# Rework of the kernel's tail: order of the last hidden block and the last two down halves, their PSUM banks and low-half split, and the row-statistics hand-off

A Trainium2 kernel in raw Bass, reviewed for correctness before it was run.

## The reference

~~~python
import numpy as np
import jax
import jax.numpy as jnp
def _softmax(x, axis=-1):
    return jax.nn.softmax(x, axis=axis)
def _gelu(x):
    return jax.nn.gelu(x, approximate=True)
def _silu(x):
    return jax.nn.silu(x)
def _sigmoid(x):
    return jax.nn.sigmoid(x)
def _layernorm(x, axis=-1, eps=1e-05):
    m = jnp.mean(x, axis=axis, keepdims=True)
    v = jnp.var(x, axis=axis, keepdims=True)
    return (x - m) / jnp.sqrt(v + eps)
def _scatter_add(tgt, idx, src, axis=0):
    return tgt.at[idx].add(src)
def _segment_sum(src, seg, n):
    return jax.ops.segment_sum(src, seg, n)
kernel_name = 'mk_prb_d1_jaxref_r4_0c5936'
def setup_inputs(seed: int=0):
    np.random.seed(seed)
    _w = jnp.asarray
    def _L0_attn_setup():
        import jax, jax.numpy as jnp
        import numpy as np
        HIDDEN = 512
        KEY = 512
        EPS = 1e-05
        key = jax.random.key(seed)
        k1, k2, k3 = jax.random.split(key, 3)
        B, S = (4, 512)
        x = jax.random.normal(k1, (B, S, HIDDEN), dtype=jnp.float32)
        bq = 1.0 / np.sqrt(HIDDEN)
        qkv = jax.random.uniform(k2, (HIDDEN, KEY * 3), minval=-bq, maxval=bq, dtype=jnp.float32)
        bo = 1.0 / np.sqrt(KEY)
        o_proj = jax.random.uniform(k3, (KEY, HIDDEN), minval=-bo, maxval=bo, dtype=jnp.float32)
        gamma = jnp.ones((HIDDEN,), dtype=jnp.float32)
        beta = jnp.zeros((HIDDEN,), dtype=jnp.float32)
        return {'x': x, 'qkv': qkv, 'o_proj': o_proj, 'gamma': gamma, 'beta': beta}
    _L0_attn_in = _L0_attn_setup()
    def _L0_ffn_setup():
        import jax, jax.numpy as jnp
        import numpy as np
        def _sparsify_2to4(h):
            B, S, I = h.shape
            g = h.reshape(B, S, I // 4, 4)
            a = jnp.abs(g)
            _, idx = jax.lax.top_k(a, 2)
            pos = jnp.arange(4)
            mask = (pos == idx[..., 0:1]) | (pos == idx[..., 1:2])
            return (g * mask.astype(g.dtype)).reshape(B, S, I)
        key = jax.random.key(seed)
        k1, k2, k3, k4 = jax.random.split(key, 4)
        B, S, H, I = (4, 512, 512, 2048)
        x = jax.random.normal(k1, (B, S, H), dtype=jnp.float32)
        w_gate = jax.random.normal(k2, (H, I), dtype=jnp.float32) / np.sqrt(H)
        w_up = jax.random.normal(k3, (H, I), dtype=jnp.float32) / np.sqrt(H)
        w_down = jax.random.normal(k4, (I, H), dtype=jnp.float32) / np.sqrt(I)
        return {'x': x, 'w_gate': w_gate, 'w_up': w_up, 'w_down': w_down}
    _L0_ffn_in = _L0_ffn_setup()
    _d = {'L0_attn_x': _L0_attn_in['x'], 'L0_attn_qkv': _L0_attn_in['qkv'], 'L0_attn_o_proj': _L0_attn_in['o_proj'], 'L0_attn_gamma': _L0_attn_in['gamma'], 'L0_attn_beta': _L0_attn_in['beta'], 'L0_ffn_w_gate': _L0_ffn_in['w_gate'], 'L0_ffn_w_up': _L0_ffn_in['w_up'], 'L0_ffn_w_down': _L0_ffn_in['w_down']}
    _x0 = _d['L0_attn_x']
    _d['L0_attn_x'] = jax.random.normal(jax.random.fold_in(jax.random.key(seed), 1), (1, 2048, 512), dtype=_x0.dtype)
    del _x0
    return _d
def reference(L0_attn_x, L0_attn_qkv, L0_attn_o_proj, L0_attn_gamma, L0_attn_beta, L0_ffn_w_gate, L0_ffn_w_up, L0_ffn_w_down):
    def _L0_attn_ref(x, qkv, o_proj, gamma, beta):
        import jax, jax.numpy as jnp
        import numpy as np
        HIDDEN = 512
        KEY = 512
        EPS = 1e-05
        residual = x
        mu = jnp.mean(x, axis=-1, keepdims=True)
        var = jnp.mean((x - mu) ** 2, axis=-1, keepdims=True)
        x_norm = (x - mu) / jnp.sqrt(var + EPS) * gamma + beta
        q = x_norm @ qkv[:, :KEY]
        k = x_norm @ qkv[:, KEY:2 * KEY]
        v = x_norm @ qkv[:, 2 * KEY:]
        scale = 1.0 / jnp.sqrt(jnp.float32(KEY))
        scores = jnp.einsum('bsk,btk->bst', q, k) * scale
        S_len = x.shape[1]
        causal = jnp.tril(jnp.ones((S_len, S_len), dtype=bool))
        scores = jnp.where(causal[None], scores, -jnp.inf)
        attn = jax.nn.softmax(scores, axis=-1)
        out = attn @ v
        out = out @ o_proj
        return out + residual
    def _L0_ffn_ref(x, w_gate, w_up, w_down):
        import jax, jax.numpy as jnp
        import numpy as np
        def _sparsify_2to4(h):
            B, S, I = h.shape
            g = h.reshape(B, S, I // 4, 4)
            a = jnp.abs(g)
            _, idx = jax.lax.top_k(a, 2)
            pos = jnp.arange(4)
            mask = (pos == idx[..., 0:1]) | (pos == idx[..., 1:2])
            return (g * mask.astype(g.dtype)).reshape(B, S, I)
        h = jax.nn.silu(jnp.einsum('bsh,hi->bsi', x, w_gate)) * jnp.einsum('bsh,hi->bsi', x, w_up)
        h_sparse = _sparsify_2to4(h)
        return jnp.einsum('bsi,ih->bsh', h_sparse, w_down)
    x = L0_attn_x
    xn = _layernorm(x, axis=-1)
    x = x + _L0_attn_ref(xn, L0_attn_qkv, L0_attn_o_proj, L0_attn_gamma, L0_attn_beta) + _L0_ffn_ref(xn, L0_ffn_w_gate, L0_ffn_w_up, L0_ffn_w_down)
    return x
_drawn_inputs = setup_inputs
def setup_inputs(seed=0):
    import zlib
    import numpy as np
    out = dict(_drawn_inputs(seed))
    spreads = {'L0_attn_gamma': (1.0, 0.6), 'L0_attn_beta': (0.0, 0.526)}
    factors = {'L0_attn_qkv': 3.124, 'L0_attn_o_proj': 2.993}
    for name, (base, spread) in spreads.items():
        noise = np.random.default_rng([zlib.crc32(name.encode()), seed]).standard_normal(out[name].shape)
        drawn = base * np.exp(spread * noise) if base else spread * noise
        out[name] = jnp.asarray(drawn.astype(out[name].dtype))
    for name, factor in factors.items():
        out[name] = (out[name] * factor).astype(out[name].dtype)
    return out
~~~

## The kernel before

This version passed the check below.

Parts that the change does not touch are left out, as marked.

~~~python
import concourse.bass as bass
from concourse import mybir
from contextlib import ExitStack
ALU = mybir.AluOpType
ACT = mybir.ActivationFunctionType
AX = mybir.AxisListType
F32 = mybir.dt.float32
F32R = mybir.dt.float32r
BF16 = mybir.dt.bfloat16
P = 128
W = 512
EPS = 1e-5
MASKED = -3.0e38
A11, A12, A22, S3, S1, S2, S4 = range(7)
B11, B21, B22, T1, T2, T3, T4 = range(7)
NOP = 7
def attention_ffn(nc, x, x_t, qkv_t, o_proj, gamma, beta, w_units, w_down, out):
    _, S, D = x.shape
    KT = D // P
    NT = S // P
    NCH = S // W
    TC = W // P
    G = 4
    NJ = w_down.shape[0] // (G * P)
    SCALE = float(D) ** -0.5
# ... lines 26 to 33 left out
    row_stats_dram = nc.dram_tensor("row_stats", (NCH, 4, TC, P), F32, kind="Internal").ap()
    xn_dram = nc.dram_tensor("xn_t", (NCH, KT, P, W), F32, kind="Internal").ap()
    resid_dram = nc.dram_tensor("resid", (NT, P, D), F32, kind="Internal").ap()
    NQ = 2 * NJ
    NWU = NQ * 4
    NDU = NJ * 2
    NU = NWU + NDU
    wop_dram = nc.dram_tensor("w_operands", (NWU, P, 2 * NOP * P), F32, kind="Internal").ap()
    dwop_dram = nc.dram_tensor("down_operands", (NJ, 2, P, 2 * 2 * D), F32, kind="Internal").ap()
# ... lines 43 to 92 left out
    RUNS = ((0, 24), (24, NU))
# ... lines 94 to 114 left out
    HEAD = 2
# ... lines 116 to 132 left out
    PROD_RING, TURN_RING, PT_RING, STAGES = 4, 3, 2, 4
    with ExitStack() as ctx:
        def sem(name):
            return ctx.enter_context(nc.semaphore(name))
        KB = 1024
# ... lines 138 to 140 left out
        bank = [ctx.enter_context(nc.psum_tensor(f"bank{b}", [P, W], F32)) for b in range(8)]
# ... lines 142 to 204 left out
        affine_loaded = sem("affine_loaded")
        xw_loaded, xt_loaded = sem("xw_loaded"), [sem(f"xt_loaded{c}") for c in range(NCH)]
        row_stat_stored, spread_loaded = sem("row_stat_stored"), sem("spread_loaded")
        xn_stored = [sem(f"xn_stored{c}") for c in range(NCH)]
        w_loaded = [[sem(f"{m}_loaded{k}") for k in range(KT)] for m in ("wq", "wk", "wv", "wo")]
        w_hi_ready = [sem(f"{m}_hi_ready") for m in ("wq", "wk", "wv", "wo")]
        w_ready = [sem(f"{m}_ready") for m in ("wq", "wk", "wv", "wo")]
        wv_early_ready = sem("wv_early_ready")
        resid_stored = sem("resid_stored")
        rows_loaded = [sem("rows_loaded0"), sem("rows_loaded1")]
        consts_ready, pool_step = sem("consts_ready"), sem("pool_step")
        stats_ready, rstd_ready, rstd2_ready, scale_ready = sem("stats_ready"), sem("rstd_ready"), sem("rstd2_ready"), sem("scale_ready")
        rows_wide_ready, rows_turned, rows_copied = sem("rows_wide_ready"), sem("rows_turned"), sem("rows_copied")
        xn_ready, xh_scaled, xh_affine, xh_hi_ready, xh_ready = (sem(n) for n in ("xn_ready", "xh_scaled", "xh_affine", "xh_hi_ready", "xh_ready"))
        turn_full, turn_hi, turn_free = sem("turn_full"), sem("turn_hi"), sem("turn_free")
        prod_full, prod_hi, prod_free = sem("prod_full"), sem("prod_hi"), sem("prod_free")
        vec_step = sem("vec_step")
        max_ready, exp_ready, group_attended, rows_ready = sem("max_ready"), sem("exp_ready"), sem("group_attended"), sem("rows_ready")
        unit_loaded, unit_stored = [sem(f"unit_loaded{s}") for s in range(STAGES)], [sem(f"unit_stored{s}") for s in range(STAGES)]
        unit_step, unit_summed, unit_hi, unit_lo = sem("unit_step"), sem("unit_summed"), sem("unit_hi"), sem("unit_lo")
        X_loaded = [sem(f"X_loaded{o}") for o in (0, 1, 2)] + [sem("X_loaded_b12")]
        X_summed, X_hi_ready, X_ready = sem("X_summed"), sem("X_hi_ready"), sem("X_ready")
        wset_loaded = [sem("wset0_loaded"), sem("wset1_loaded")]
        dw_loaded, acc_loaded, out_stored = sem("dw_loaded"), sem("acc_loaded"), sem("out_stored")
        full = [sem("gate_full"), sem("up_full")]
# ... lines 230 to 234 left out
        PICK = 11
        X_ORDER = (B11, B21, T2, T3, T1, B22, T4)
        F_P1, F_P2, F_P6, F_P7, F_P5, F_P3, F_P4, FILLS = 1, 2, 3, 4, 5, 6, 7, 7
        N_Q = 2 * NQ
        ND = N_Q
# ... lines 240 to 259 left out
        def b_tile(n, r):
            return hid_b[(2 * n + r) % 8]
        def unit_of(d, r):
            n = 2 * (d // 2) + r // 2
            return a_tile(n, r % 2) if d % 2 == 0 else b_tile(n, r % 2)
        down_half = [*range(ND - 2), ND - 1, ND - 2]
        def mag_at(i):
            return mag if i < ND - 2 else last_mag[i - (ND - 2)]
        def hs_hi_at(i):
            return hs_hi if i < ND - 2 else last_hi[i - (ND - 2)]
        def hs_lo_at(i):
            return hs_lo if i < ND - 2 else last_lo[i - (ND - 2)]
        def a_free(n):
            return G * (2 * ((n - 3) // 2) + 1) if n >= 3 else 0
        def b_free(n):
            return G * (2 * ((n - 4) // 2) + 2) if n >= 4 else 0
        @block.sync
        def _(sp):
            for k in range(KT):
                for m in (0, 1):
                    sp.dma_start(w_raw(m, k), qkv_tiles[m, k]).then_inc(w_loaded[m][k], 16)
            sp.dma_start(xw[:], x_chunks[0]).then_inc(xw_loaded, 16)
            sp.dma_start(gamma_t[:], gamma).then_inc(affine_loaded, 16)
            sp.dma_start(beta_t[:], beta).then_inc(affine_loaded, 16)
            for k in range(KT):
# ... lines 285 to 294 left out
            def load_unit(u):
                s = u % STAGES
                if u == 0:
                    sp.wait_ge(prod_full, prod_no["qk_weight", 0, KT - 1] + 1)
                    sp.wait_ge(rows_turned, 4)
                if u == RUNS[1][0]:
                    sp.wait_ge(prod_full, prod_no["z", NCH - 1, KT - 1] + 1)
# ... lines 302 to 308 left out
            def store_unit(u):
                s = u % STAGES
                sp.wait_ge(unit_lo, u + 1)
                if is_down(u):
                    dst = dwop_dram[(u - NWU) // 2, (u - NWU) % 2].rearrange("p (h x) -> p h x", h=2)
                    sp.dma_start(dst[:, 0, :], stage_of(d_hi, u)[:].bitcast(F32).rearrange("p r d -> p (r d)")).then_inc(unit_stored[s], 16)
                    sp.dma_start(dst[:, 1, :], stage_of(d_lo, u)[:].bitcast(F32).rearrange("p r d -> p (r d)")).then_inc(unit_stored[s], 16)
                else:
                    dst = wop_dram[u].rearrange("p (h x) -> p h x", h=2)
                    sp.dma_start(dst[:, 0, :], stage_of(u_hi, u)[:].bitcast(F32).rearrange("p o i -> p (o i)")).then_inc(unit_stored[s], 16)
                    sp.dma_start(dst[:, 1, :], stage_of(u_lo, u)[:].bitcast(F32).rearrange("p o i -> p (o i)")).then_inc(unit_stored[s], 16)
            def load_X(p, o, k0, c):
# ... lines 321 to 375 left out
        def _(pool):
# ... lines 377 to 390 left out
            for kind, n, k in steps:
# ... lines 392 to 402 left out
                elif kind == "split" and pool_splits(n, k):
                    pool.wait_ge(w_hi_ready[n], k + 1)
                    nc.gpsimd.tensor_tensor(turned[n][1][:, k, :], w_raw(n, k), turned[n][0][:, k, :].bitcast(F32),
                                            ALU.subtract).then_inc(wv_early_ready, 1)
                elif kind == "unit":
                    if in_run(n, k) and not is_down(n):
                        s, t = n % STAGES, stage_of(u_raw, n)
                        pool.wait_ge(unit_loaded[s], 16 * (n // STAGES + 1))
                        nc.gpsimd.tensor_tensor(t[:, S1, :], t[:, S3, :], t[:, A22, :], ALU.add).then_inc(unit_step, 1)
                        pool.wait_ge(unit_step, 3 * n + 1)
                        nc.gpsimd.tensor_tensor(t[:, S2, :], t[:, S1, :], t[:, A11, :], ALU.subtract).then_inc(unit_step, 1)
                        nc.gpsimd.tensor_tensor(t[:, S3, :], t[:, A11, :], t[:, S3, :], ALU.subtract).then_inc(unit_step, 1)
                        pool.wait_ge(unit_step, 3 * n + 3)
                        nc.gpsimd.tensor_tensor(t[:, S4, :], t[:, A12, :], t[:, S2, :], ALU.subtract).then_inc(unit_summed, 1)
                    u = n - 1
                    if in_run(u, k):
                        pool.wait_ge(unit_hi, u + 1)
                        if is_down(u):
                            nc.gpsimd.tensor_tensor(stage_of(d_lo, u)[:], stage_of(d_raw, u)[:], stage_of(d_hi, u)[:].bitcast(F32),
                                                    ALU.subtract).then_inc(unit_lo, 1)
                        else:
                            nc.gpsimd.tensor_tensor(stage_of(u_lo, u)[:], stage_of(u_raw, u)[:], stage_of(u_hi, u)[:].bitcast(F32),
                                                    ALU.subtract).then_inc(unit_lo, 1)
            for d in range(ND):
                for r in range(G):
                    pool.wait_ge(hs_hi_ready, G * d + r + 1)
                    nc.gpsimd.tensor_tensor(hs_lo_at(d)[r][:], unit_of(down_half[d], r)[:], hs_hi_at(d)[:, r, :].bitcast(F32),
                                            ALU.subtract).then_inc(hs_ready, 1)
        @block.tensor
        def _(pe):
            def three(dst, pairs, **flags):
                for n, ((l_hi, l_lo), (r_hi, r_lo)) in enumerate(pairs):
                    pe.matmul(dst, l_hi, r_hi, start=(n == 0 and flags.get("first", True)), stop=False)
                    pe.matmul(dst, l_hi, r_lo, start=False, stop=False)
                    last = pe.matmul(dst, l_lo, r_hi, start=False, stop=(n == len(pairs) - 1 and flags.get("last", True)))
                return last
# ... lines 439 to 448 left out
            def turn_rows(n):
                no = turn_no["row_turn", n]
                if no >= TURN_RING:
                    pe.wait_ge(turn_free, no - TURN_RING + 1)
                pe.wait_ge(xn_ready, 2)
                pe.wait_ge(scale_ready, n + 1)
                pe.transpose(turn_bank[no % TURN_RING][0:4 * TC, 0:P], row_stat[:, n, :, :, :].rearrange("p v t o -> p (v t o)"),
                             ident[:]).then_inc(turn_full, 1)
            def turn_probs(n, g):
                no = turn_no["probs", n, g]
                dst_bank = turn_bank[no % TURN_RING]
                if no >= TURN_RING:
                    pe.wait_ge(turn_free, no - TURN_RING + 1)
                for b, t in enumerate(key_tiles(n)[g]):
                    last = pe.transpose(dst_bank[:, b * P:(b + 1) * P], raw[:, n % 2, t * P:(t + 1) * P], ident[:])
                last.then_inc(turn_full, 1)
            def attend_group(n, g):
                keys, slot = key_tiles(n)[g], group_no[n, g] % PT_RING
                pe.wait_ge(turn_free, turn_no["probs", n, g] + 1)
                three(o_bank[:], [((pT_hi[:, slot, b * P:(b + 1) * P], pT_lo[:, slot, b * P:(b + 1) * P]),
                                   (v_hi[g][:, b, :], v_lo[g][:, b, :])) for b, t in enumerate(keys)],
                      first=(g == 0), last=(g == len(key_tiles(n)) - 1)).then_inc(group_attended, 1)
            pe.wait_ge(consts_ready, 2)
            for kind, n, k in steps:
# ... lines 473 to 533 left out
            def block_product(m, n, w_op, x_op, dst, first):
                for kt in range(2):
# ... lines 536 to 539 left out
                    last = pe.matmul(dst[:], u[:, 1, :], x_hi, start=False, stop=(kt == 1), skip_group_check=True)
                last.then_inc(full[m], 1)
            def gate_up(n):
                X, Y, Z = bank[0:2], bank[2:4], bank[4:6]
# ... lines 544 to 549 left out
                if n:
                    pe.wait_ge(silu_ready, 4 * (n - 1) + 3)
                block_product(0, n, A11, B11, X[0], True)
                if n:
                    pe.wait_ge(hid_ready, 4 * (n - 1) + 3)
                block_product(1, n, A11, B11, X[1], True)
                X_wait(1)
                for m in range(2):
                    if n:
                        pe.wait_ge(summed[m], 3 * (n - 1) + 1)
                    block_product(m, n, A12, B21, Y[m], True)
                X_wait(2)
# ... lines 562 to 565 left out
                for m in range(2):
                    if n:
                        pe.wait_ge(summed[m], 3 * (n - 1) + 3)
                    block_product(m, n, S3, T3, Z[m], True)
                X_wait(4)
                for m in range(2):
                    pe.wait_ge(kept[m], 3 * n + 2)
                    block_product(m, n, S1, T1, X[m], False)
                X_wait(5)
                for m in range(2):
                    pe.wait_ge(kept[m], 3 * n + 3)
                    block_product(m, n, S4, B22, X[m], False)
                X_wait(6)
                for m in range(2):
                    pe.wait_ge(summed[m], 3 * n + 2)
                    block_product(m, n, A22, T4, Z[m], False)
            def down(d):
                if d % 2 == 0:
                    pe.wait_ge(dw_loaded, 32 * (d // 2 + 1))
                for t in range(TC):
                    no = TC * d + t
                    if no >= 2:
                        pe.wait_ge(added, no - 1)
                    for r in range(G):
                        if t == 0:
                            pe.wait_ge(hs_ready, G * d + r + 1)
                        dst = bank[6 + no % 2][:]
                        s_hi, s_lo = hs_hi_at(d)[:, r, t * P:(t + 1) * P], hs_lo_at(d)[r][:, t * P:(t + 1) * P]
                        d_h, d_l = dw[:, r // 2, 0, r % 2, :], dw[:, r // 2, 1, r % 2, :]
                        pe.matmul(dst, s_hi, d_h, start=(r == 0), stop=False)
                        pe.matmul(dst, s_hi, d_l, start=False, stop=False)
                        last = pe.matmul(dst, s_lo, d_h, start=False, stop=(r == G - 1))
                    last.then_inc(down_full, 1)
            for n in range(N_Q + 2):
                if n < N_Q:
                    gate_up(n)
                if n == 1:
                    pe.wait_ge(rows_ready, NT)
                if n >= 2:
                    down(n - 2)
        @block.scalar
        def _(act):
# ... lines 608 to 619 left out
            def X_loads():
# ... lines 621 to 623 left out
                for o, k0, c in ((B11, 0, 0), (T3, 0, 1), (B22, 2, 1), (B21, 2, 0)):
                    act.dma_start(X_raw[o][:], xn_dram[c, k0:k0 + 2].rearrange("k p w -> p k w")).then_inc(X_loaded[3 if o == T3 else o], 16)
            def X_halves(p):
                for i, o in enumerate(X_ORDER):
# ... lines 628 to 631 left out
                    if p:
                        act.wait_ge(full[1], FILLS * (NQ - 1) + i + 1)
                    nc.scalar.copy(X_hi[o][:], X_raw[o][:]).then_inc(X_hi_ready, 1)
            affines = 0
            exp_done = set()
            for kind, n, k in steps:
# ... lines 638 to 651 left out
                elif kind in ("qk_weight", "vo_weight", "z", "v"):
# ... lines 653 to 657 left out
                    if (kind, n, k) == ("v", NCH - 1, 0):
                        act.wait_ge(xn_ready, 2 * NCH)
                    nc.scalar.copy(dst[:, k, :], prod_bank[no % PROD_RING][:]).then_inc(prod_hi, 1)
                elif kind == "unit" and in_run(n - 1, k):
                    u = n - 1
                    if is_down(u):
                        act.wait_ge(unit_loaded[u % STAGES], 16 * (u // STAGES + 1))
                        nc.scalar.copy(stage_of(d_hi, u)[:], stage_of(d_raw, u)[:]).then_inc(unit_hi, 1)
                    else:
                        act.wait_ge(unit_summed, u + 1)
                        nc.scalar.copy(stage_of(u_hi, u)[:], stage_of(u_raw, u)[:]).then_inc(unit_hi, 1)
                elif kind == "xw_load":
                    act.wait_ge(stats_ready, n)
                    act.dma_start(xw[:], x_chunks[n]).then_inc(xw_loaded, 16)
                elif kind == "row_store":
                    act.wait_ge(rows_copied, n)
                    act.dma_start(row_stats_dram[n].rearrange("v t p -> (v t) p"), rows_turned_t[0:4 * TC, :]).then_inc(row_stat_stored, 16)
                elif kind == "row_spread":
                    act.wait_ge(row_stat_stored, 16 * n)
                    if n == 2:
                        act.wait_ge(xn_ready, 2 * n)
                    if n == NCH - 1:
                        for s in range(STAGES):
                            act.wait_ge(unit_stored[s], 32 * ((RUNS[0][1] - 1 - s) // STAGES + 1))
                    act.dma_start(spread[n][:], row_stats_dram[n].rearrange("v t p -> v (t p)").partition_broadcast(P)).then_inc(spread_loaded, 16)
                elif kind == "xt_load":
                    act.wait_ge(stats_ready, NCH)
                    for h in range(2):
# ... lines 686 to 711 left out
            X_halves(0)
            def snapshot(m, n, fill, src, dst, wait_hid, wait_hs):
                act.wait_ge(full[m], FILLS * n + fill)
                if wait_hid:
                    act.wait_ge(hid_ready, wait_hid)
                if wait_hs:
                    act.wait_ge(hs_ready, wait_hs)
                nc.scalar.copy(dst[:], src[:]).then_inc(kept[m], 1)
            def magnitude(i, r):
                nc.scalar.activation(mag_at(i)[:, r, :], unit_of(down_half[i], r)[:], ACT.Abs).then_inc(mag_ready, 1)
            def kept_hi(i):
                for r in range(G):
                    act.wait_ge(picked, G * i + r + 1)
                    nc.scalar.copy(hs_hi_at(i)[:, r, :], unit_of(down_half[i], r)[:]).then_inc(hs_hi_ready, 1)
            def last_silu(n):
                act.wait_ge(summed[0], 3 * n + 3)
                nc.scalar.activation(g_sum[1][:], g_sum[1][:], ACT.Silu).then_inc(silu_ready, 1)
            for n in range(N_Q):
                i = n - 2
                if i >= 0:
                    act.wait_ge(down_full, TC * i)
                    for r in range(G):
                        if r % 2 == 0:
                            act.wait_ge(hid_ready, 4 * (2 * (i // 2) + r // 2 + 1))
                        magnitude(i, r)
                snapshot(0, n, F_P1, bank[0], g_sum[0], 4 * (n - 1) + 1 if n else 0, 0)
                snapshot(1, n, F_P1, bank[1], a_tile(n, 0), 0, a_free(n))
                act.wait_ge(summed[0], 3 * n + 1)
                nc.scalar.activation(g_sum[0][:], g_sum[0][:], ACT.Silu).then_inc(silu_ready, 1)
                snapshot(0, n, F_P6, bank[0], g_sum[1], 4 * (n - 1) + 4 if n else 0, 0)
                snapshot(1, n, F_P6, bank[1], a_tile(n, 1), 0, 0)
# ... lines 743 to 746 left out
                if i >= 0:
                    kept_hi(i)
                act.wait_ge(summed[0], 3 * n + 2)
                nc.scalar.activation(g_sum[2][:], g_sum[2][:], ACT.Silu).then_inc(silu_ready, 1)
                act.wait_ge(full[0], FILLS * n + F_P3)
                if n:
                    act.wait_ge(hid_ready, 4 * (n - 1) + 3)
                nc.scalar.activation(g_sum[3][:], bank[0][:], ACT.Silu).then_inc(silu_ready, 1)
                if n < N_Q - 1:
                    last_silu(n)
                if n == NQ - 1:
                    X_halves(1)
            act.wait_ge(hid_ready, 4 * (N_Q - 1))
            act.wait_ge(full[1], FILLS * (N_Q - 1))
            magnitude(ND - 2, 0)
            magnitude(ND - 2, 1)
            act.wait_ge(hid_ready, 4 * (N_Q - 1) + 2)
            magnitude(ND - 2, 3)
            act.wait_ge(hid_ready, 4 * (N_Q - 1) + 3)
            magnitude(ND - 2, 2)
            last_silu(N_Q - 1)
            act.wait_ge(hid_ready, 4 * N_Q)
            act.wait_ge(full[1], FILLS * N_Q)
            for r in range(G):
                magnitude(ND - 1, r)
            kept_hi(ND - 2)
            kept_hi(ND - 1)
        @block.vector
        def _(dve):
            made = [0]
            def step(ins):
                made[0] += 1
                ins.then_inc(vec_step, 1)
                return made[0]
            def probs_lo(n, g):
                no = turn_no["probs", n, g]
                width, slot = len(key_tiles(n)[g]) * P, group_no[n, g] % PT_RING
                dve.wait_ge(turn_hi, group_no[n, g] + 1)
                nc.vector.tensor_tensor(pT_lo[:, slot, 0:width], turn_bank[no % TURN_RING][:, 0:width], pT_hi[:, slot, 0:width].bitcast(F32),
                                        ALU.subtract).then_inc(turn_free, 1)
            def row_over(c, row):
                src = row_bank[row][:].rearrange("p (o w) -> p o w", o=1) if c == 0 else spread[c][:, row:row + 1, :]
                return src.broadcast_to((P, 2, W))
            def X_sum(p, dst, a, b):
                nc.vector.tensor_tensor(X_raw[dst][:], X_raw[a][:], X_raw[b][:], ALU.subtract).then_inc(X_summed, 1)
            def X_lo_half(p, i):
                o = X_ORDER[i]
                dve.wait_ge(X_hi_ready, NOP * p + i + 1)
                nc.vector.tensor_tensor(X_lo[o][:], X_raw[o][:], X_hi[o][:].bitcast(F32), ALU.subtract).then_inc(X_ready, 1)
            def X_first(p):
                dve.wait_ge(X_loaded[B11], 16 * (p + 1))
                dve.wait_ge(X_loaded[3], 16 * (p + 1))
                if p:
                    dve.wait_ge(full[1], FILLS * (NQ - 1) + F_P5)
                X_sum(p, T1, T3, B11)
            def X_second(p):
# ... lines 803 to 805 left out
            def X_third(p):
                dve.wait_ge(X_loaded[B21], 16 * (p + 1))
                dve.wait_ge(X_summed, 4 * p + 2)
                if p:
                    dve.wait_ge(full[1], FILLS * (NQ - 1) + F_P4)
                X_sum(p, T4, B21, T2)
            def X_fourth(p):
                X_sum(p, T3, B22, T3)
            for kind, n, k in steps:
                if kind == "split" and not pool_splits(n, k):
                    dve.wait_ge(w_hi_ready[n], k + 1)
                    nc.vector.tensor_tensor(turned[n][1][:, k, :], w_raw(n, k), turned[n][0][:, k, :].bitcast(F32),
                                            ALU.subtract).then_inc(w_ready[n], 1)
                elif kind == "stat":
                    if k == 0:
# ... lines 821 to 824 left out
                elif kind == "x_stats":
                    dve.wait_ge(vec_step, stats_made)
                    for t in range(TC):
                        last = nc.vector.bn_aggr(mean_var[:, n * TC + t, :], stats[:, t, :])
                    last.then_inc(stats_ready, 1)
                elif kind == "x_scale":
                    dve.wait_ge(rstd2_ready, n + 1)
# ... lines 832 to 841 left out
                elif kind == "x_rows":
                    dve.wait_ge(scale_ready, 1)
                    for row in (2, 3, 0, 1):
                        nc.vector.tensor_scalar(rows_wide[:, row, :, :], row_stat[:, 0, row, :, :].broadcast_to((P, TC, P)), 1.0, None,
                                                ALU.mult).then_inc(rows_wide_ready, 1)
                elif kind == "xh_pre":
                    dve.wait_ge(xt_loaded[n], 32)
                    if n:
                        dve.wait_ge(spread_loaded, 16 * n)
                    else:
                        dve.wait_ge(rows_turned, 2)
                    for h in range(2):
                        part = xh_raw[n][:, 2 * h:2 * h + 2, :]
                        done = step(nc.vector.tensor_tensor(part, xt_raw[n][h][:], row_over(n, 2), ALU.mult))
                        dve.wait_ge(vec_step, done)
                        nc.vector.tensor_tensor(part, part, row_over(n, 3), ALU.add).then_inc(xh_scaled, 1)
                elif kind == "xn":
                    if n == 0:
                        dve.wait_ge(rows_turned, 4)
                    t = xt_raw[n][k]
                    done = step(nc.vector.tensor_tensor(t[:], t[:], row_over(n, 0), ALU.mult))
                    dve.wait_ge(vec_step, done)
                    nc.vector.tensor_tensor(t[:], t[:], row_over(n, 1), ALU.add).then_inc(xn_ready, 1)
                elif kind == "row_turn":
                    no = turn_no[kind, n]
                    dve.wait_ge(turn_full, no + 1)
                    if n >= 2:
                        dve.wait_ge(row_stat_stored, 16 * (n - 1))
                    nc.vector.tensor_copy(rows_turned_t[0:4 * TC, :], turn_bank[no % TURN_RING][0:4 * TC, 0:P]).then_inc(turn_free, 1)
                    dve.wait_ge(turn_free, no + 1)
                    dve.sem_inc(rows_copied, 1)
                elif kind == "xh":
                    dve.wait_ge(xh_hi_ready, KT * n + k + 1)
                    nc.vector.tensor_tensor(xT_lo[n][:, k, :], xh_raw[n][:, k, :], xT_hi[n][:, k, :].bitcast(F32),
                                            ALU.subtract).then_inc(xh_ready, 1)
                elif kind in ("qk_weight", "vo_weight", "z", "v"):
                    no = prod_no[kind, n, k]
                    dst_hi, dst_lo = {"qk_weight": (mu_hi, mu_lo), "vo_weight": (vo_hi, vo_lo), "z": (zg_hi, zg_lo),
                                      "v": (v_hi[n], v_lo[n])}[kind]
                    dve.wait_ge(prod_hi, split_no[kind, n, k] + 1)
                    if (kind, n, k) == ("v", NCH - 1, 0):
                        dve.wait_ge(xn_stored[n], 32)
                    nc.vector.tensor_tensor(dst_lo[:, k, :], prod_bank[no % PROD_RING][:], dst_hi[:, k, :].bitcast(F32),
                                            ALU.subtract).then_inc(prod_free, 1)
                elif kind == "scores":
                    groups, slot, parts = key_tiles(n), n % 2, 0
# ... lines 888 to 891 left out
                    for g, keys in enumerate(groups):
# ... lines 893 to 896 left out
                        if full_w:
# ... lines 898 to 900 left out
                            if g < len(groups) - 1:
                                last.then_inc(prod_free, 1)
                    diagonal = raw[:, slot, n * P:(n + 1) * P]
                    nc.vector.tensor_tensor(diagonal, src[:, full_w:full_w + P], causal[:], ALU.add).then_inc(prod_free, 1)
                    dve.wait_ge(prod_free, prod_no[kind, n, len(groups) - 1] + 1)
                    done = step(nc.vector.reduce_max(part_max[:, slot, parts:parts + 1], diagonal, AX.X))
# ... lines 907 to 915 left out
                elif kind == "attend":
# ... lines 917 to 933 left out
                    nc.vector.scalar_tensor_tensor(out=rows[:, slot, :], in0=o_bank[:], scalar=inv_sum[:, n:n + 1],
                                                   in1=rows[:, slot, :], op0=ALU.mult, op1=ALU.add).then_inc(rows_ready, 1)
            def add_sum(m, n, src, fill, dst, snaps):
                dve.wait_ge(full[m], FILLS * n + fill)
                dve.wait_ge(kept[m], 3 * n + snaps)
                nc.vector.tensor_tensor(dst[:], src[:], dst[:], ALU.add).then_inc(summed[m], 1)
            def hidden(n, result, sums, silu, up):
                dve.wait_ge(silu_ready, 4 * n + result)
                if sums:
                    dve.wait_ge(summed[1], 3 * n + sums)
                nc.vector.tensor_tensor(up[:], silu[:], up[:], ALU.mult).then_inc(hid_ready, 1)
            def add_down(i, t):
                no, d = TC * i + t, down_half[i]
                tile = (d % 2) * TC + t
                if i % NQ < 2 and t == 0:
                    dve.wait_ge(acc_loaded, 16 * (i // NQ + 1))
                dve.wait_ge(down_full, no + 1)
                nc.vector.tensor_tensor(acc[:, tile, :], bank[6 + no % 2][:], acc[:, tile, :], ALU.add).then_inc(added, 1)
            def first_beats(i):
                dve.wait_ge(mag_ready, G * (i + 1))
                m = mag_at(i)
                nc.vector.tensor_tensor(beats_a[:], m[:, 0:G:2, :], m[:, 1:G:2, :], ALU.is_ge).then_inc(pick_step, 1)
                nc.vector.tensor_tensor(beats_b[:], m[:, 0:2, :], m[:, 2:4, :], ALU.is_ge).then_inc(pick_step, 1)
            def last_beats(i):
                m = mag_at(i)
                nc.vector.tensor_tensor(beats_c[:, 0, :], m[:, 0, :], m[:, 3, :], ALU.is_ge).then_inc(pick_step, 1)
                nc.vector.tensor_tensor(beats_c[:, 1, :], m[:, 1, :], m[:, 2, :], ALU.is_ge).then_inc(pick_step, 1)
            def count_beats(i):
                picks = i * PICK
                dve.wait_ge(pick_step, picks + 4)
                nc.vector.tensor_tensor(pair_sum[:], beats_b[:], beats_c[:], ALU.add).then_inc(pick_step, 1)
                dve.wait_ge(pick_step, picks + 5)
                nc.vector.tensor_tensor(beats_b[:, 0, :], beats_b[:, 0, :], beats_c[:, 1, :], ALU.add).then_inc(pick_step, 1)
                nc.vector.tensor_tensor(beats_b[:, 1, :], beats_b[:, 1, :], beats_c[:, 0, :], ALU.add).then_inc(pick_step, 1)
                dve.wait_ge(pick_step, picks + 7)
                nc.vector.tensor_tensor(pair_sum[:, 0, :], pair_sum[:, 0, :], beats_a[:, 0, :], ALU.add).then_inc(pick_step, 1)
                nc.vector.tensor_tensor(pair_sum[:, 1, :], pair_sum[:, 1, :], beats_a[:, 0, :], ALU.subtract).then_inc(pick_step, 1)
                nc.vector.tensor_tensor(beats_b[:, 0, :], beats_a[:, 1, :], beats_b[:, 0, :], ALU.subtract).then_inc(pick_step, 1)
                nc.vector.tensor_tensor(beats_b[:, 1, :], beats_b[:, 1, :], beats_a[:, 1, :], ALU.add).then_inc(pick_step, 1)
                dve.wait_ge(pick_step, picks + PICK)
            def keep(i, r):
                wins, bound, rule = ((pair_sum[:, 0, :], 2.0, ALU.is_ge), (pair_sum[:, 1, :], 1.0, ALU.is_ge),
                                     (beats_b[:, 0, :], 0.0, ALU.is_ge), (beats_b[:, 1, :], 1.0, ALU.is_le))[r]
                h = unit_of(down_half[i], r)
                nc.vector.scalar_tensor_tensor(out=h[:], in0=wins, scalar=bound, in1=h[:], op0=rule, op1=ALU.mult).then_inc(picked, 1)
            def last_block(n):
                add_sum(0, n, bank[4], F_P4, g_sum[1], 3)
                add_sum(1, n, bank[5], F_P4, a_tile(n, 1), 3)
                hidden(n, 4, 3, g_sum[1], a_tile(n, 1))
            for n in range(N_Q):
# ... lines 984 to 1001 left out
                hidden(n, 2, 2, g_sum[2], b_tile(n, 1))
                dve.wait_ge(full[1], FILLS * n + F_P3)
                dve.wait_ge(silu_ready, 4 * n + 3)
                if b_free(n):
                    dve.wait_ge(hs_ready, b_free(n))
                if n == 1:
                    dve.wait_ge(resid_stored, 16 * NT)
                nc.vector.tensor_tensor(b_tile(n, 0)[:], g_sum[3][:], bank[1][:], ALU.mult).then_inc(hid_ready, 1)
                if n < N_Q - 1:
                    last_block(n)
# ... lines 1012 to 1017 left out
                    X_fourth(1)
                    dve.wait_ge(X_summed, 8)
                    X_lo_half(1, 0)
                    add_down(i, 2)
                    X_lo_half(1, 1)
                    X_lo_half(1, 2)
                    add_down(i, 3)
                    for o in range(3, NOP):
                        X_lo_half(1, o)
                elif picks and n < N_Q - 1:
                    for t in range(TC):
                        add_down(i, t)
            i = ND - 3
            first_beats(i + 1)
            last_block(N_Q - 1)
            last_beats(i + 1)
            add_down(i, 0)
            count_beats(i + 1)
            keep(i + 1, 0)
            add_down(i, 1)
            for r in range(1, G):
                keep(i + 1, r)
            add_down(i, 2)
            dve.wait_ge(picked, G * (i + 2))
            first_beats(i + 2)
            add_down(i, 3)
            last_beats(i + 2)
            count_beats(i + 2)
            for r in range(G):
                keep(i + 2, r)
            for t in range(TC):
                add_down(i + 1, t)
            for t in range(TC):
                add_down(i + 2, t)
INPUTS = ["L0_attn_x", "x_t", "L0_attn_qkv", "L0_attn_o_proj", "L0_attn_gamma", "L0_attn_beta",
          "w_units", "L0_ffn_w_down"]
def kernel(**inputs):
    import numpy as np
    import concourse.bacc as bacc
    from concourse.bass_utils import run_bass_kernel_spmd
    given = {name: np.asarray(a) for name, a in inputs.items()}
    x = given["L0_attn_x"]
    def unit_blocks(w):
# ... lines 1061 to 1075 left out
    for name in INPUTS:
        a = np.ascontiguousarray(laid[name])
        arrays[name] = a
        args.append(nc.dram_tensor(name, a.shape, mybir.dt.from_np(a.dtype), kind="ExternalInput").ap())
    result = nc.dram_tensor("result", x.shape, F32, kind="ExternalOutput").ap()
# ... lines 1081 to 1084 left out
~~~

## The change

The tail should no longer serialise on two PSUM banks and on the Pool engine. The last three down halves spread over banks that the finished gate/up products leave free. The low halves of the last two down halves are computed on the Vector engine, interleaved with the mask step, and the last hidden block moves behind the first of those halves. The row-statistics store waits directly on the semaphore that the row copy already increments, so `rows_copied` goes away.

~~~diff
--- before.py
+++ after.py
@@ -213,9 +213,9 @@
         resid_stored = sem("resid_stored")
         rows_loaded = [sem("rows_loaded0"), sem("rows_loaded1")]
         consts_ready, pool_step = sem("consts_ready"), sem("pool_step")
         stats_ready, rstd_ready, rstd2_ready, scale_ready = sem("stats_ready"), sem("rstd_ready"), sem("rstd2_ready"), sem("scale_ready")
-        rows_wide_ready, rows_turned, rows_copied = sem("rows_wide_ready"), sem("rows_turned"), sem("rows_copied")
+        rows_wide_ready, rows_turned = sem("rows_wide_ready"), sem("rows_turned")
         xn_ready, xh_scaled, xh_affine, xh_hi_ready, xh_ready = (sem(n) for n in ("xn_ready", "xh_scaled", "xh_affine", "xh_hi_ready", "xh_ready"))
         turn_full, turn_hi, turn_free = sem("turn_full"), sem("turn_hi"), sem("turn_free")
         prod_full, prod_hi, prod_free = sem("prod_full"), sem("prod_hi"), sem("prod_free")
         vec_step = sem("vec_step")
@@ -268,8 +268,10 @@
         def hs_hi_at(i):
             return hs_hi if i < ND - 2 else last_hi[i - (ND - 2)]
         def hs_lo_at(i):
             return hs_lo if i < ND - 2 else last_lo[i - (ND - 2)]
+        def down_bank(i, t):
+            return bank[((6, 7, 2, 3), (0, 1, 4, 5), (6, 7, 2, 3))[i - (ND - 3)][t] if i >= ND - 3 else 6 + (TC * i + t) % 2]
         def a_free(n):
             return G * (2 * ((n - 3) // 2) + 1) if n >= 3 else 0
         def b_free(n):
             return G * (2 * ((n - 4) // 2) + 2) if n >= 4 else 0
@@ -422,9 +424,9 @@
                                                     ALU.subtract).then_inc(unit_lo, 1)
                         else:
                             nc.gpsimd.tensor_tensor(stage_of(u_lo, u)[:], stage_of(u_raw, u)[:], stage_of(u_hi, u)[:].bitcast(F32),
                                                     ALU.subtract).then_inc(unit_lo, 1)
-            for d in range(ND):
+            for d in range(ND - 2):
                 for r in range(G):
                     pool.wait_ge(hs_hi_ready, G * d + r + 1)
                     nc.gpsimd.tensor_tensor(hs_lo_at(d)[r][:], unit_of(down_half[d], r)[:], hs_hi_at(d)[:, r, :].bitcast(F32),
                                             ALU.subtract).then_inc(hs_ready, 1)
@@ -578,20 +580,34 @@
                 X_wait(6)
                 for m in range(2):
                     pe.wait_ge(summed[m], 3 * n + 2)
                     block_product(m, n, A22, T4, Z[m], False)
-            def down(d):
-                if d % 2 == 0:
-                    pe.wait_ge(dw_loaded, 32 * (d // 2 + 1))
-                for t in range(TC):
-                    no = TC * d + t
+            def bank_free(i, t):
+                no, last = TC * i + t, N_Q - 1
+                if i < ND - 3 or (i == ND - 3 and t < 2):
                     if no >= 2:
                         pe.wait_ge(added, no - 1)
+                elif i == ND - 3:
+                    pe.wait_ge(summed[t - 2], 3 * last + 1)
+                elif i == ND - 2:
+                    if t == 0:
+                        pe.wait_ge(silu_ready, 4 * last + 3)
+                    elif t == 1:
+                        pe.wait_ge(hid_ready, 4 * last + 3)
+                    else:
+                        pe.wait_ge(summed[t - 2], 3 * last + 3)
+                else:
+                    pe.wait_ge(added, TC * (ND - 3) + t + 1)
+            def down(i):
+                if i % 2 == 0:
+                    pe.wait_ge(dw_loaded, 32 * (i // 2 + 1))
+                for t in range(TC):
+                    bank_free(i, t)
+                    dst = down_bank(i, t)[:]
                     for r in range(G):
                         if t == 0:
-                            pe.wait_ge(hs_ready, G * d + r + 1)
-                        dst = bank[6 + no % 2][:]
-                        s_hi, s_lo = hs_hi_at(d)[:, r, t * P:(t + 1) * P], hs_lo_at(d)[r][:, t * P:(t + 1) * P]
+                            pe.wait_ge(hs_ready, G * i + r + 1)
+                        s_hi, s_lo = hs_hi_at(i)[:, r, t * P:(t + 1) * P], hs_lo_at(i)[r][:, t * P:(t + 1) * P]
                         d_h, d_l = dw[:, r // 2, 0, r % 2, :], dw[:, r // 2, 1, r % 2, :]
                         pe.matmul(dst, s_hi, d_h, start=(r == 0), stop=False)
                         pe.matmul(dst, s_hi, d_l, start=False, stop=False)
                         last = pe.matmul(dst, s_lo, d_h, start=False, stop=(r == G - 1))
@@ -669,9 +685,9 @@
                 elif kind == "xw_load":
                     act.wait_ge(stats_ready, n)
                     act.dma_start(xw[:], x_chunks[n]).then_inc(xw_loaded, 16)
                 elif kind == "row_store":
-                    act.wait_ge(rows_copied, n)
+                    act.wait_ge(turn_free, turn_no["row_turn", n] + 1)
                     act.dma_start(row_stats_dram[n].rearrange("v t p -> (v t) p"), rows_turned_t[0:4 * TC, :]).then_inc(row_stat_stored, 16)
                 elif kind == "row_spread":
                     act.wait_ge(row_stat_stored, 16 * n)
                     if n == 2:
@@ -763,14 +779,15 @@
             act.wait_ge(hid_ready, 4 * (N_Q - 1) + 2)
             magnitude(ND - 2, 3)
             act.wait_ge(hid_ready, 4 * (N_Q - 1) + 3)
             magnitude(ND - 2, 2)
+            act.wait_ge(full[1], FILLS * N_Q)
+            for r in range(G - 1):
+                magnitude(ND - 1, r)
+            kept_hi(ND - 2)
             last_silu(N_Q - 1)
             act.wait_ge(hid_ready, 4 * N_Q)
-            act.wait_ge(full[1], FILLS * N_Q)
-            for r in range(G):
-                magnitude(ND - 1, r)
-            kept_hi(ND - 2)
+            magnitude(ND - 1, G - 1)
             kept_hi(ND - 1)
         @block.vector
         def _(dve):
             made = [0]
@@ -867,10 +884,8 @@
                     dve.wait_ge(turn_full, no + 1)
                     if n >= 2:
                         dve.wait_ge(row_stat_stored, 16 * (n - 1))
                     nc.vector.tensor_copy(rows_turned_t[0:4 * TC, :], turn_bank[no % TURN_RING][0:4 * TC, 0:P]).then_inc(turn_free, 1)
-                    dve.wait_ge(turn_free, no + 1)
-                    dve.sem_inc(rows_copied, 1)
                 elif kind == "xh":
                     dve.wait_ge(xh_hi_ready, KT * n + k + 1)
                     nc.vector.tensor_tensor(xT_lo[n][:, k, :], xh_raw[n][:, k, :], xT_hi[n][:, k, :].bitcast(F32),
                                             ALU.subtract).then_inc(xh_ready, 1)
@@ -947,9 +962,9 @@
                 tile = (d % 2) * TC + t
                 if i % NQ < 2 and t == 0:
                     dve.wait_ge(acc_loaded, 16 * (i // NQ + 1))
                 dve.wait_ge(down_full, no + 1)
-                nc.vector.tensor_tensor(acc[:, tile, :], bank[6 + no % 2][:], acc[:, tile, :], ALU.add).then_inc(added, 1)
+                nc.vector.tensor_tensor(acc[:, tile, :], down_bank(i, t)[:], acc[:, tile, :], ALU.add).then_inc(added, 1)
             def first_beats(i):
                 dve.wait_ge(mag_ready, G * (i + 1))
                 m = mag_at(i)
                 nc.vector.tensor_tensor(beats_a[:], m[:, 0:G:2, :], m[:, 1:G:2, :], ALU.is_ge).then_inc(pick_step, 1)
@@ -1026,26 +1041,35 @@
                         X_lo_half(1, o)
                 elif picks and n < N_Q - 1:
                     for t in range(TC):
                         add_down(i, t)
+            def kept_lo(i, r):
+                dve.wait_ge(hs_hi_ready, G * i + r + 1)
+                nc.vector.tensor_tensor(hs_lo_at(i)[r][:], unit_of(down_half[i], r)[:], hs_hi_at(i)[:, r, :].bitcast(F32),
+                                        ALU.subtract).then_inc(hs_ready, 1)
             i = ND - 3
             first_beats(i + 1)
-            last_block(N_Q - 1)
             last_beats(i + 1)
-            add_down(i, 0)
             count_beats(i + 1)
             keep(i + 1, 0)
-            add_down(i, 1)
             for r in range(1, G):
                 keep(i + 1, r)
-            add_down(i, 2)
+                kept_lo(i + 1, r - 1)
+            kept_lo(i + 1, G - 1)
+            last_block(N_Q - 1)
+            add_down(i, 0)
+            add_down(i, 1)
             dve.wait_ge(picked, G * (i + 2))
             first_beats(i + 2)
-            add_down(i, 3)
             last_beats(i + 2)
             count_beats(i + 2)
-            for r in range(G):
+            keep(i + 2, 0)
+            for r in range(1, G):
                 keep(i + 2, r)
+                kept_lo(i + 2, r - 1)
+            kept_lo(i + 2, G - 1)
+            add_down(i, 2)
+            add_down(i, 3)
             for t in range(TC):
                 add_down(i + 1, t)
             for t in range(TC):
                 add_down(i + 2, t)
~~~

## The check

The check is the build for the chip, then a run in the instruction-level simulator with its race detector on. The run must end, and the outputs must be finite and agree with the reference within bounds. The ways it can end:

A. it passes
B. a data race: two accesses to the same memory (SBUF, PSUM or DRAM) that nothing orders, a PSUM bank conflict among them
C. a semaphore race: a wait that different increments can meet, or an increment or clear that is not ordered with a wait and can change what the wait sees
D. deadlock or hang: instructions wait on each other for ever, whether the build finds the cycle, the simulator stops, or the run times out
E. NaN or inf turns up in an output or on the way
F. wrong values: finite, but they differ from the reference by more than the check allows
G. a read of memory that was never written or still holds another tile's data, or an access out of bounds
H. the build refuses the kernel: no space, an operand or instruction that the hardware rules do not allow, or a check of the builder such as low-precision accumulation
I. the chip stops the program with an error

## The review, before the run

Sizes: NJ = 4, NQ = 8, N_Q = ND = 16, TC = G = 4. The tail is halves 13, 14 and 15.

**Row hand-off.** `rows_turned_t` is written by the Vector copy, which increments `turn_free`, and is read by ACT's DMA. ACT now waits for `turn_no["row_turn", n] + 1`. In the visible code only Vector increments `turn_free`, in ring order, so this count names that copy. The next overwrite still waits on `row_stat_stored`. Safe.

**PSUM reuse.**
- Half 13 uses banks 6, 7, 2, 3. Banks 6 and 7 need `added` 51 and 52, which half 12 supplies. Banks 2 and 3 need `summed[m] >= 46`, the first `add_sum` of n = 15, their last reader.
- Half 14 uses 0, 1, 4, 5. Bank 0 is last read by the third Silu (`silu_ready` 63), bank 1 by the `b_tile(n, 0)` multiply (`hid_ready` 63), and banks 4 and 5 by `last_block` (`summed` 48).
- Half 15 reuses half 13's banks after `added` 53 to 56.
- PE and `add_down` share `down_bank`. Every bank is ordered.

**Deadlock.**
- `kept_lo(14, 0)` needs `hs_hi_ready` 57, hence ACT past `full[1] >= 112`. PE reaches that with `summed` 47, which precedes `last_block`.
- `kept_hi(14)` needs only `picked`, which `keep` supplies ahead of each `kept_lo`.
- `last_silu` then meets `last_block`, and `hid_ready` 64 releases `magnitude(15, 3)`.
- Half 13 fills all four banks without needing its own adds. No cycle.

**Magnitudes.** Half 15 holds a(14,0), a(14,1), a(15,0), a(15,1). The first three are final by `hid_ready` 61, and ACT has waited for 63. The fourth waits for 64. Pick counts stay at 11 per half, and `beats_*` and `pair_sum` stay ordered through `picked` and `mag_ready`.

**`hs_ready`, the place that deserves least trust.** Pool now supplies increments 1 to 56 (`for d in range(ND - 2)`). Vector supplies the last eight in `kept_lo`. PE's `down(13)` waits `pe.wait_ge(hs_ready, G * i + r + 1)`, which is 53 to 56, and means Pool's writes of `hs_lo` for half 13.

The question is what holds Vector's first increment behind Pool's 56th:
- `kept_lo(14, 0)` waits only for `hs_hi_ready >= 57`, an ACT increment. ACT got there through `picked`, `mag_ready` and `full[1] >= 112`.
- `full[1] = 112` is the end of `gate_up(15)`, which PE issues before `down(13)`. It says nothing about waits 53 to 56.
- The other `hs_ready` waits stop earlier: `a_free(15)` = 4·13 = 52 and `b_free(15)` = 4·12 = 48.
- Pool's only signal for half 13 is `hs_ready` itself.
- `add_down(13, 0)` would carry the order through `down_full` 53, but the change places it after all four `kept_lo(14, ·)` calls.

So with the semaphore at 52 and Pool late, four Vector increments can bring it to 56. PE would then read `hs_lo` for half 13 before Pool writes it. In likely timing Pool finishes long before, so values would come out right. The order is still not established: two engines' unordered increments can meet one wait.

The visible code otherwise keeps a counter to one engine's increments or orders the hand-over. `wv_early_ready` for Pool beside `w_ready` for Vector is an example. The old code had Pool alone on `hs_ready`. A race detector should report the PE wait.

**Remaining doubt.** Allocations of `last_hi`, `last_lo` and `last_mag` are not shown. Those of half 14 are now written before `last_block`, so an overlap with `g_sum` would be a data race. The retained `full[1]` waits suggest they overlap gate/up operands, which are finished by 112.

**Numerics.** The subtract is the same, only on another engine. Shapes and the bitcast are unchanged.

A 20%, B 11%, C 61%, D 3%, E 1%, F 2%, G 1%, H 1%, I 0%.

Forecast: C

## The result

The version failed with a semaphore race.

~~~text
SemaphoreRace: DVE (I-8249) increments semaphore 200:hs_ready from 56 to 57 and is not ordered after PE (I-5256)'s wait for it >= 53, which can be met by Pool (I-1083) (incremented it to 53) and also by this update: on hardware the wait may pass after either.
~~~

## The repair

A later version passed the same check. Against the failing version:

~~~diff
--- before.py
+++ after.py
@@ -225,18 +225,19 @@
         X_loaded = [sem(f"X_loaded{o}") for o in (0, 1, 2)] + [sem("X_loaded_b12")]
         X_summed, X_hi_ready, X_ready = sem("X_summed"), sem("X_hi_ready"), sem("X_ready")
         wset_loaded = [sem("wset0_loaded"), sem("wset1_loaded")]
         dw_loaded, acc_loaded, out_stored = sem("dw_loaded"), sem("acc_loaded"), sem("out_stored")
         full = [sem("gate_full"), sem("up_full")]
         kept = [sem("gate_kept"), sem("up_kept")]
         summed = [sem("gate_summed"), sem("up_summed")]
         silu_ready, hid_ready, mag_ready = sem("silu_ready"), sem("hid_ready"), sem("mag_ready")
         pick_step, picked, hs_hi_ready, hs_ready = sem("pick_step"), sem("picked"), sem("hs_hi_ready"), sem("hs_ready")
+        last_hs_ready = sem("last_hs_ready")
         down_full, added = sem("down_full"), sem("added")
         PICK = 11
         X_ORDER = (B11, B21, T2, T3, T1, B22, T4)
         F_P1, F_P2, F_P6, F_P7, F_P5, F_P3, F_P4, FILLS = 1, 2, 3, 4, 5, 6, 7, 7
         N_Q = 2 * NQ
         ND = N_Q
         block = ctx.enter_context(nc.Block())
         def w_raw(m, k):
             return (raw if m < 2 else first_raw)[:, m % 2, k * W:(k + 1) * W]
@@ -598,20 +599,22 @@
                 else:
                     pe.wait_ge(added, TC * (ND - 3) + t + 1)
             def down(i):
                 if i % 2 == 0:
                     pe.wait_ge(dw_loaded, 32 * (i // 2 + 1))
                 for t in range(TC):
                     bank_free(i, t)
                     dst = down_bank(i, t)[:]
                     for r in range(G):
-                        if t == 0:
+                        if t == 0 and i < ND - 2:
                             pe.wait_ge(hs_ready, G * i + r + 1)
+                        elif t == 0:
+                            pe.wait_ge(last_hs_ready, G * (i - (ND - 2)) + r + 1)
                         s_hi, s_lo = hs_hi_at(i)[:, r, t * P:(t + 1) * P], hs_lo_at(i)[r][:, t * P:(t + 1) * P]
                         d_h, d_l = dw[:, r // 2, 0, r % 2, :], dw[:, r // 2, 1, r % 2, :]
                         pe.matmul(dst, s_hi, d_h, start=(r == 0), stop=False)
                         pe.matmul(dst, s_hi, d_l, start=False, stop=False)
                         last = pe.matmul(dst, s_lo, d_h, start=False, stop=(r == G - 1))
                     last.then_inc(down_full, 1)
             for n in range(N_Q + 2):
                 if n < N_Q:
                     gate_up(n)
@@ -956,18 +959,20 @@
                 dve.wait_ge(silu_ready, 4 * n + result)
                 if sums:
                     dve.wait_ge(summed[1], 3 * n + sums)
                 nc.vector.tensor_tensor(up[:], silu[:], up[:], ALU.mult).then_inc(hid_ready, 1)
             def add_down(i, t):
                 no, d = TC * i + t, down_half[i]
                 tile = (d % 2) * TC + t
                 if i % NQ < 2 and t == 0:
                     dve.wait_ge(acc_loaded, 16 * (i // NQ + 1))
+                if i == ND - 2:
+                    dve.wait_ge(added, no - TC + 1)
                 dve.wait_ge(down_full, no + 1)
                 nc.vector.tensor_tensor(acc[:, tile, :], down_bank(i, t)[:], acc[:, tile, :], ALU.add).then_inc(added, 1)
             def first_beats(i):
                 dve.wait_ge(mag_ready, G * (i + 1))
                 m = mag_at(i)
                 nc.vector.tensor_tensor(beats_a[:], m[:, 0:G:2, :], m[:, 1:G:2, :], ALU.is_ge).then_inc(pick_step, 1)
                 nc.vector.tensor_tensor(beats_b[:], m[:, 0:2, :], m[:, 2:4, :], ALU.is_ge).then_inc(pick_step, 1)
             def last_beats(i):
                 m = mag_at(i)
@@ -1039,19 +1044,19 @@
                     add_down(i, 3)
                     for o in range(3, NOP):
                         X_lo_half(1, o)
                 elif picks and n < N_Q - 1:
                     for t in range(TC):
                         add_down(i, t)
             def kept_lo(i, r):
                 dve.wait_ge(hs_hi_ready, G * i + r + 1)
                 nc.vector.tensor_tensor(hs_lo_at(i)[r][:], unit_of(down_half[i], r)[:], hs_hi_at(i)[:, r, :].bitcast(F32),
-                                        ALU.subtract).then_inc(hs_ready, 1)
+                                        ALU.subtract).then_inc(last_hs_ready, 1)
             i = ND - 3
             first_beats(i + 1)
             last_beats(i + 1)
             count_beats(i + 1)
             keep(i + 1, 0)
             for r in range(1, G):
                 keep(i + 1, r)
                 kept_lo(i + 1, r - 1)
             kept_lo(i + 1, G - 1)
~~~

## Which parts matter

Each of these was run through the same check:

- only the part of the repair at lines 234 to 234 (from `down_full, added = sem("down_full"), sem("added")`) of the failing version: failed with a semaphore race, as before
- only the part of the repair at lines 965 to 965 (from `dve.wait_ge(down_full, no + 1)`) of the failing version: failed with a semaphore race, as before
- the repair without its part at lines 607 to 609 (from `if t == 0:`) of the failing version: deadlocked ("DeadlockException: Deadlock detected! / simulate(): machine quiescent with 41 timeline(s) still parked — deadlock: /   core 0 I-5313: parked on DeviceAcquire { device: Engine { engine: PE, component: WAIT_STAGE }, role: OTHER, parts: DeviceParts { mask: 65535, mode: 0 } }")
- the repair without its part at lines 965 to 965 (from `dve.wait_ge(down_full, no + 1)`) of the failing version: failed with a data race ("RaceCondition: Single-core race (core 0) / READ(acc_167) without proper synchronization with prior op WRITE(acc_167) which is DVE instruction #834, but this READ is only synchronized with DVE instructions through #831. / Prior Instruction I-8301 : DVE TensorTensor wait:S[down_full]>=55 out=[dt.float32@acc_167_set+3072:[[4096, 128], [1, 512]]] in=[dt.float32@bank2_set:[[512, 128], [1, 512]], dt.float32@acc_167_set+3072:[[4096, 128], [1, 512]]] op=AluOpType.add  update:S[added]++1")
- the repair without its part at lines 1048 to 1048 (from `ALU.subtract).then_inc(hs_ready, 1)`) of the failing version: failed with a semaphore race, as before

## Why

`hs_ready` has two incrementing engines after the change, and nothing orders them around PE's waits for half index 13.

**The counts.** ND is 16 and G is 4. Pool now runs `for d in range(ND - 2):`, so it supplies increments 1 to 56. Vector supplies eight more through `kept_lo`, whose subtract ends in `.then_inc(hs_ready, 1)`. PE's `down(13)` waits `pe.wait_ge(hs_ready, G * i + r + 1)`, which is 53 to 56, meaning Pool's four low halves of index 13.

**The missing order.**
- `kept_lo(14, 0)` waits only for `hs_hi_ready` 57, an ACT increment.
- Behind it lie `picked`, `mag_ready` and `full[1] >= 112`. PE raises that last count in `gate_up(15)`, before `down(13)` in its own order.
- `down_full` 53 would show that the waits had passed. `add_down(13, 0)` waits for it, but now stands after all four `kept_lo(14, ·)` calls.
- Earlier waits are covered: `a_free(15)` is 52, and PE's waits 49 to 52 in `down(12)` precede `gate_up(15)`.

So 53 is the first exposed wait, and it is the one the message names. Counting every wait and operation as one instruction, I-8249 is the subtract of `kept_lo(14, 0)`: the 52 steps from it to I-8301, the `down_full >= 55` add of the later message, match the code. In that run the count went from 56 to 57, but the same update could have met the wait at 53.

**What removes the semaphore race.** Three pieces act together. Line 234 creates `last_hs_ready`, line 1048 moves Vector's increments to it, and lines 607 to 609 make PE wait on it for indices 14 and 15. Each semaphore then has one incrementing engine, so a count again names one write. This is a cure.
- Line 234 alone changes nothing.
- Without line 1048 the same race returns.
- Without lines 607 to 609 the run deadlocks. PE finishes `down(13)` and in `down(14)` waits for `hs_ready` 57. Pool's loop ends at 56, and Vector's `kept_lo` calls raise the other semaphore, so nobody will supply 57. I-5313 lies 57 instructions after I-5256, as the code counts: 48 matmuls, four `hs_ready` waits, three bank waits for t = 1 to 3, then `dw_loaded` and `silu_ready`.

**A second fault, hidden behind the first.** `down_half[13]` is 13 and `down_half[14]` is 15, both odd, so both add into `acc` tiles 4 to 7. Before the change, PE waited for `added >= no - 1` ahead of every down product but the first two. That made `down_full` 57 + t imply that `add_down(13, t)` was done. The new `bank_free` for index 14 waits on `silu_ready`, `hid_ready` and `summed` instead, so the read-after-write on `acc` lost its order.

The run without line 965 shows this. The named write waits for `down_full >= 55`, reads bank 2 and writes `acc` offset 3072, tile 6: that is `add_down(13, 2)`. Tiles 4 and 5 were written before the index-15 mask steps, whose waits cover them. Line 965's `added >= no - TC + 1`, 53 + t, restores the order directly. It has nothing to do with the semaphore race; alone, it leaves that race as before.

The `rows_copied` removal and the new bank table stay in the passing version unchanged. The runs do not show whether Pool could really be late enough for wrong values.

## On a chip

By the code, if Pool were late, PE's waits for 53 to 56 could pass on Vector's increments, and PE would multiply by an `hs_lo` that Pool has not yet rewritten for index 13: silently wrong values. The Trainium skill's "Trainium Architecture — The Big Picture" says that engines run in parallel and are ordered only by semaphores; how likely Pool is to be that late is not shown. For the `acc` race, the skill's "VectorE: DVE Perf Modes" says that Vector order alone does not make a read-after-write safe, but that one intervening Vector operation removed the stale read it measured; three stand between the two adds here, so harm there is doubtful.

## The review in hindsight

The review was right in both letter and cause. The deciding step was to ask what holds Vector's first increment behind Pool's 56th, and to follow `hs_hi_ready` 57 back to `full[1] = 112`, "which PE issues before `down(13)`". It also saw that `add_down(13, 0)` would carry the order but stands too late.

There is one real flaw. The PSUM section closes with "PE and `add_down` share `down_bank`. Every bank is ordered", and stops at the banks. It never asked what the deleted `added` waits had ordered besides banks. The `acc` tile index `(d % 2) * TC + t`, with `down_half` ending in 13, 15, 14, shows that indices 13 and 14 add into the same four tiles. The new `bank_free` for index 14 contains no wait on `added`. That data race was readable in the diff together with the code before it, and a repair of `hs_ready` alone would have failed on it.

The remark that "Pool finishes long before" in likely timing agrees with the message, in which the count already stood at 56 at Vector's first increment; the review rightly did not take it for an order.

## What to carry to other kernels

When part of a loop moves to another engine, check every wait on the semaphore it increments: the second engine's first increment must be ordered behind each wait that the first engine should meet, or behind the first engine's last increment, or the second engine needs its own semaphore. Change increments and waits together, since moving only the increments ended in a deadlock here. When a wait is replaced because a buffer moved, list everything the old wait ordered, including accumulators that one engine reads and writes again. The first reported race can hide another, so check the repaired code for both.
